# A change to a kernel

A Trainium2 kernel in raw Bass. Each change is traced through the code before it is run; then its result is given, and at the end why.

## The inputs

The reference program's inputs, by name, type and shape:

~~~text
L0_attn_x: float32 [1, 2048, 128]
L0_attn_phazor_init_re: float32 [128]
L0_attn_phazor_init_im: float32 [128]
L0_attn_phazor_angle: float32 [128]
L0_attn_ln_minus_ln_phazor_abs: float32 [128]
L0_attn_last_conv_re: float32 [128]
L0_attn_last_conv_im: float32 [128]
L0_attn_ln_phazor_scale: float32 [128]
L0_ffn_W_r: float32 [128, 128]
L0_ffn_W_k: float32 [128, 128]
L0_ffn_W_v: float32 [128, 128]
L0_ffn_mu_r: float32 [128]
L0_ffn_mu_k: float32 [128]
L1_attn_norm_g: float32 [128]
L1_attn_norm_b: float32 [128]
L1_attn_f_Win: float32 [512, 128]
L1_attn_f_convw: float32 [256, 1, 4]
L1_attn_f_convb: float32 [256]
L1_attn_f_Wx: float32 [40, 256]
L1_attn_f_Wdt: float32 [256, 8]
L1_attn_f_bdt: float32 [256]
L1_attn_f_Alog: float32 [256, 16]
L1_attn_f_D: float32 [256]
L1_attn_f_Wout: float32 [128, 256]
L1_attn_b_Win: float32 [512, 128]
L1_attn_b_convw: float32 [256, 1, 4]
L1_attn_b_convb: float32 [256]
L1_attn_b_Wx: float32 [40, 256]
L1_attn_b_Wdt: float32 [256, 8]
L1_attn_b_bdt: float32 [256]
L1_attn_b_Alog: float32 [256, 16]
L1_attn_b_D: float32 [256]
L1_attn_b_Wout: float32 [128, 256]
L1_ffn_ln1_g: float32 [128]
L1_ffn_ln1_b: float32 [128]
L1_ffn_ln2_g: float32 [128]
L1_ffn_ln2_b: float32 [128]
L1_ffn_wq: float32 [128, 128]
L1_ffn_bq: float32 [128]
L1_ffn_wk: float32 [128, 128]
L1_ffn_bk: float32 [128]
L1_ffn_wv: float32 [128, 128]
L1_ffn_bv: float32 [128]
L1_ffn_wo: float32 [128, 128]
L1_ffn_bo: float32 [128]
L1_ffn_gate_w: float32 [128, 8]
L1_ffn_gate_b: float32 [8]
L1_ffn_w1: float32 [8, 128, 512]
L1_ffn_b1: float32 [8, 512]
L1_ffn_w2: float32 [8, 512, 128]
L1_ffn_b2: float32 [8, 128]
~~~

## The kernel

This version passes the check below. Parts that the changes do not touch are left out, as marked.

~~~python
from contextlib import ExitStack
import numpy as np
import concourse.bass as bass
from concourse import mybir
F32 = mybir.dt.float32
BF16 = mybir.dt.bfloat16
I32 = mybir.dt.int32
ALU = mybir.AluOpType
ACT = mybir.ActivationFunctionType
AX = mybir.AxisListType
P = 128
T = 2048
NT = T // P
CH = 512
NCH = T // CH
TPC = CH // P
EPS = 1e-5
TWO_PI = 2 * np.pi
SIN_SCALE = 6.283185
ROUND = 12582912.0
NH, HD = 16, 8
NE, NF = 8, 512
NFB = NF // P
DI, NS, KC, DR = 256, 16, 4, 8
NB = DI // P
VECS = ["init_re", "init_im", "angle", "lnml", "lc_re", "lc_im", "ln_scale", "mu_r", "mu_k",
# ... lines 27 to 34 stand in the diff
    def enter_sem(self, nc, name):
        handle = nc.alloc_semaphore(name=name)
        self.sems.append(handle)
        return handle
    def end_stage(self, nc):
        nc.clear_and_free_semaphores(self.sems)
        nc.all_engine_barrier()
        self.sems = []
def natural(dram):
    return dram.rearrange("o (i p) d -> p (o i) d", p=P)
def layer0_stage(nc, S, dr):
    with ExitStack() as ctx:
        def sb(name, shape, dt=F32):
            return ctx.enter_context(nc.sbuf_tensor(name, shape, dt))
        def sem(name):
            return S.enter_sem(nc, name)
        X = sb("l0_x", [P, NT, P])
        XN = sb("l0_xn", [P, NT, P])
# ... lines 53 to 74 left out
        W = sb("l0_w", [P, 3, P])
        sc = sb("l0_sc", [P, 16])
        (decay, dec_s, r_abs, gate, freq, a_re, a_im, na_im, l_re, l_im, tmp1, tmp2, in_re, in_im, tmp3,
         _) = [sc[:, i:i + 1] for i in range(16)]
        ident_w = S.ident
        banks = S.banks
        x_in = [sem(f"l0_x_in{q}") for q in range(4)]
        vec_in, w_in = sem("l0_vec_in"), sem("l0_w_in")
        pool_c, dve_c, act_c = sem("l0_pool_chain"), sem("l0_dve_chain"), sem("l0_act_chain")
        ident_ready = sem("l0_ident_ready")
        tok_ready = sem("l0_tok_ready")
        decay_ready, decs_ready, rabs_ready = sem("l0_decay"), sem("l0_decs"), sem("l0_rabs")
# ... lines 87 to 94 left out
        block = ctx.enter_context(nc.Block())
        def V(name):
            return S.vec[:, VCOL[name]:VCOL[name] + 1]
        @block.sync
        def _(sp):
            sp.dma_start(S.vec[:, :], dr["vecs"]).then_inc(vec_in, 16)
            for q in range(4):
                sp.dma_start(X[:, 4 * q:4 * q + 4, :], natural(dr["x"])[:, 4 * q:4 * q + 4, :]).then_inc(x_in[q], 16)
            sp.dma_start(W[:, :, :], dr["w_mix"].rearrange("m c d -> c m d")).then_inc(w_in, 16)
            sp.wait_ge(w_in, 16)
        @block.gpsimd
        def _(pool):
# ... lines 107 to 111 left out
            pool.affine_select(out=S.ident[:, :], in_=S.ident[:, :], compare_op=ALU.not_equal, fill=1.0,
                               base=0, pattern=[[-1, P]], channel_multiplier=1).then_inc(ident_ready, 1)
# ... lines 114 to 159 left out
            def link(ins):
                count[0] += 1
                ins.then_inc(dve_c, 1)
                dve.wait_ge(dve_c, count[0])
# ... lines 164 to 303 left out
DM = DQ + 3
VW = 32
def attention_prep_stage(nc, S, dr):
    with ExitStack() as ctx:
        def sb(name, shape, dt=F32):
            return ctx.enter_context(nc.sbuf_tensor(name, shape, dt))
        def sem(name):
            return S.enter_sem(nc, name)
        W = sb("ap_w", [P, 3, P])
        bv = sb("ap_bv", [P, P])
        hn = sb("ap_hn", [P, T])
        rem = sb("ap_rem", [P, T])
        parts = sb("ap_parts", [P, 3, T], BF16)
        banks = S.banks
        w_in, dve_c = sem("ap_w_in"), sem("ap_dve_chain")
        ones_ready, ones_in = sem("ap_ones_ready"), sem("ap_ones_in")
        hn_ready, qk_psum, v_psum = sem("ap_hn"), sem("ap_qk_psum"), sem("ap_v_psum")
        f_ready, hi_ready, v_ready = sem("ap_f"), sem("ap_hi"), sem("ap_v")
        rem1_ready, parts_ready = sem("ap_rem1"), sem("ap_parts_ready")
        stored = [sem("ap_stored_q"), sem("ap_stored_k")]
        block = ctx.enter_context(nc.Block())
        def V(name):
            return S.vec[:, VCOL[name]:VCOL[name] + 1]
# ... lines 327 to 341 left out
        def _(pool):
            pool.memset(S.ones[:, :], 1.0).then_inc(ones_ready, 1)
        @block.scalar
        def _(act):
            for w, bias in enumerate(("bq", "bk")):
                if w:
                    act.wait_ge(parts_ready, w)
                    act.wait_ge(stored[0], 16)
                for c in range(NCH):
                    act.wait_ge(qk_psum, NCH * w + c + 1)
                    act.activation(rem[:, c * CH:(c + 1) * CH], banks[4 * w + c][:, :], ACT.Identity,
                                   bias=V(bias)).then_inc(f_ready, 1)
                act.wait_ge(f_ready, NCH * (w + 1))
                act.activation(parts[:, 0, :], rem[:, :], ACT.Copy).then_inc(hi_ready, 1)
# ... lines 356 to 358 left out
            def link(ins):
                count[0] += 1
                ins.then_inc(dve_c, 1)
                dve.wait_ge(dve_c, count[0])
# ... lines 363 to 391 left out
def attention_stage(nc, S, dr):
    with ExitStack() as ctx:
        def sb(name, shape, dt=F32):
            return ctx.enter_context(nc.sbuf_tensor(name, shape, dt))
        def sem(name):
            return S.enter_sem(nc, name)
# ... lines 398 to 414 left out
        o_bank, ring = S.banks[4], S.banks[5:8]
        loaded = [[sem(f"at_loaded{g}{jp}") for jp in range(HG // 2)] for g in range(NG)]
        mrow_in = sem("at_mrow_in")
        ring_full, ring_free = sem("at_ring_full"), sem("at_ring_free")
        neg_ready, split, m3_ready = sem("at_neg"), sem("at_split"), sem("at_m3")
# ... lines 420 to 422 left out
        block = ctx.enter_context(nc.Block())
# ... lines 424 to 669 left out
def attention_out_stage(nc, S, dr):
    with ExitStack() as ctx:
        def sb(name, shape, dt=F32):
            return ctx.enter_context(nc.sbuf_tensor(name, shape, dt))
        def sem(name):
            return S.enter_sem(nc, name)
        W = sb("ao_w", [P, P])
# ... lines 677 to 679 left out
        w_in, oT_psum, oT_ready, proj_done, dve_c = (sem("ao_w_in"), sem("ao_oT_psum"), sem("ao_oT_ready"),
                                                     sem("ao_proj"), sem("ao_dve_chain"))
        nat_ready = sem("ao_nat_ready")
        banks = S.banks
        block = ctx.enter_context(nc.Block())
        @block.sync
        def _(sp):
            sp.dma_start(W[:, :], dr["wo"]).then_inc(w_in, 16)
            sp.dma_start(bo[:, :], dr["bo"]).then_inc(w_in, 16)
            sp.wait_ge(w_in, 32)
        @block.scalar
        def _(act):
            for c in range(NCH):
                act.wait_ge(oT_psum, c + 1)
                act.activation(oT[:, c * CH:(c + 1) * CH], banks[c][:, :], ACT.Copy).then_inc(oT_ready, 1)
        @block.tensor
        def _(pe):
            for c in range(NCH):
                pe.wait_ge(nat_ready, c + 1)
                for i in range(TPC):
                    mm = pe.transpose(banks[c][:, P * i:P * (i + 1)], nat[:, TPC * c + i, :], S.ident[:, :])
                mm.then_inc(oT_psum, 1)
            pe.wait_ge(w_in, 32)
            for c in range(NCH):
                pe.wait_ge(oT_ready, c + 1)
                for i in range(TPC):
                    t = TPC * c + i
                    mm = pe.matmul(banks[4 + c][:, P * i:P * (i + 1)], oT[:, P * t:P * (t + 1)], W[:, :],
                                   start=True, stop=True)
                mm.then_inc(proj_done, 1)
        @block.vector
        def _(dve):
            for c in range(NCH):
                tiles = slice(TPC * c, TPC * (c + 1))
                dve.tensor_copy(nat[:, tiles, :].rearrange("p i (g d) -> p g i d", g=NG),
                                S.v[:, :, tiles, :]).then_inc(nat_ready, 1)
            dve.wait_ge(w_in, 32)
            for c in range(NCH):
# ... lines 718 to 720 left out
                dve.tensor_tensor(x2, x2, banks[4 + c][:, :].rearrange("p (i d) -> p i d", d=P), ALU.add).then_inc(dve_c, 1)
                dve.wait_ge(dve_c, 3 * c + 1)
                dve.tensor_tensor(x2, x2, bo[:, :].unsqueeze(1).to_broadcast([P, TPC, P]), ALU.add).then_inc(dve_c, 1)
                dve.wait_ge(dve_c, 3 * c + 2)
                dve.tensor_tensor(r, r, x2, ALU.add).then_inc(dve_c, 1)
def attention(nc, S, dr):
    with ExitStack() as ctx:
        S.qk_dram = [nc.dram_tensor(f"{n}_parts", [3, P, T], BF16).ap() for n in "qk"]
        S.v = ctx.enter_context(nc.sbuf_tensor("at_v", [P, NG, NT, HG * HD], F32))[:, :, :, :]
        S.identb = ctx.enter_context(nc.sbuf_tensor("identb", [P, P], BF16))
        with ExitStack() as big:
            S.qs = big.enter_context(nc.sbuf_tensor("at_qs", [P, 2, HG * T], BF16))
            S.ks = big.enter_context(nc.sbuf_tensor("at_ks", [P, 2, HG * T], BF16))
            S.qm = big.enter_context(nc.sbuf_tensor("at_qm", [P, 2, HG // 2 * T], BF16))
            S.km = big.enter_context(nc.sbuf_tensor("at_km", [P, 2, HG // 2 * T], BF16))
            with ExitStack() as c2:
                S.ones = c2.enter_context(nc.sbuf_tensor("at_ones", [3, T], BF16))
                attention_prep_stage(nc, S, dr)
                S.end_stage(nc)
            attention_stage(nc, S, dr)
            S.end_stage(nc)
# ... lines 742 to 748 stand in the diff
        def sb(n, shape, dt=F32):
            return ctx.enter_context(nc.sbuf_tensor(f"mp{name}_{n}", shape, dt))
# ... lines 751 to 889 stand in the diff
        def sb(n, shape, dt=F32):
# ... lines 891 to 981 stand in the diff
    with ExitStack() as ctx:
        def sem(n):
            return S.enter_sem(nc, f"mo{name}_{n}")
        w_out = ctx.enter_context(nc.sbuf_tensor(f"mo{name}_w", [P, NB, P], F32))
        nat = ctx.enter_context(nc.sbuf_tensor(f"mo{name}_nat", [P, NCH, CH], F32))
        w_load, out_psum, nat_ready, turned, added = sem("w_load"), sem("psum"), sem("nat_ready"), sem("turned"), sem("added")
        banks = S.banks
        block = ctx.enter_context(nc.Block())
        @block.sync
        def _(sp):
            sp.dma_start(w_out[:, :, :], dr["w_out"][d].rearrange("(b p) e -> p b e", p=P)).then_inc(w_load, 16)
            sp.wait_ge(w_load, 16)
        @block.tensor
        def _(pe):
            pe.wait_ge(w_load, 16)
            for c in range(NCH):
                for i in range(TPC):
                    t = TPC * c + i
                    for b in range(NB):
                        mm = pe.matmul(banks[c][:, P * i:P * (i + 1)], S.zs[:, b, P * t:P * (t + 1)], w_out[:, b, :],
                                       start=(b == 0), stop=(b == NB - 1))
                mm.then_inc(out_psum, 1)
# ... lines 1004 to 1008 left out
        def _(act):
            if d:
                for c in range(NCH):
                    act.wait_ge(out_psum, c + 1)
                    act.activation(nat[:, c, :], banks[c], ACT.Copy).then_inc(nat_ready, 1)
        @block.vector
        def _(dve):
            for c in range(NCH):
                if d == 0:
                    dve.wait_ge(out_psum, c + 1)
                    r = S.res[:, TPC * c:TPC * (c + 1), :]
                    dve.tensor_tensor(r, r, banks[c].rearrange("p (i d) -> p i d", d=P), ALU.add).then_inc(added, 1)
                else:
                    dve.wait_ge(turned, c + 1)
                    for i in range(TPC):
                        r = S.res[:, NT - 1 - (TPC * c + i), :]
                        dve.tensor_tensor(r, r, banks[4 + c][:, P * i:P * (i + 1)], ALU.add).then_inc(added, 1)
def mamba(nc, S, dr):
# ... lines 1027 to 1044 stand in the diff
    with ExitStack() as ctx:
        def sb(n, shape, dt=F32):
            return ctx.enter_context(nc.sbuf_tensor(f"xp_{n}", shape, dt))
        def sem(n):
            return S.enter_sem(nc, f"xp_{n}")
        st6, mv = sb("st6", [P, NT, 6]), sb("mv", [P, NT, 2])
        lnv, rstd = sb("lnv", [P, NT]), sb("rstd", [P, NT])
        xn = sb("xn", [P, NT, P])
# ... lines 1053 to 1056 left out
        banks = S.banks
        w_load, rank_ready, dve_c, act_c = sem("w_load"), sem("rank"), sem("dve_chain"), sem("act_chain")
        var_ready, rstd_ready, xn_ready, xn_psum, hn_ready = sem("var"), sem("rstd"), sem("xn_r"), sem("xn_psum"), sem("hn_r")
        lg_psum, oh_ready, ohT_psum, ohT_ready, b2_psum = sem("lg_psum"), sem("oh_r"), sem("ohT_psum"), sem("ohT_r"), sem("b2_psum")
        block = ctx.enter_context(nc.Block())
        def V(n):
            return S.vec[:, VCOL[n]:VCOL[n] + 1]
        @block.sync
        def _(sp):
            sp.dma_start(gw[:, :], dr["gate_w"]).then_inc(w_load, 16)
            sp.dma_start(gb[:, :], dr["gate_b"]).then_inc(w_load, 16)
            sp.dma_start(b2[:, :], dr["b2"]).then_inc(w_load, 16)
            sp.wait_ge(w_load, 48)
        @block.gpsimd
        def _(pool):
            pool.iota(rank_i[:, :], pattern=[[-1, NE]], base=NE, channel_multiplier=0).then_inc(rank_ready, 1)
        @block.scalar
        def _(act):
            act.wait_ge(var_ready, 1)
            act.activation(lnv[:, :], lnv[:, :], ACT.Ln).then_inc(act_c, 1)
            act.wait_ge(act_c, 1)
            act.activation(rstd[:, :], lnv[:, :], ACT.Exp, scale=-0.5).then_inc(rstd_ready, 1)
            for c in range(NCH):
                act.wait_ge(xn_psum, c + 1)
                act.activation(S.hn2[:, c * CH:(c + 1) * CH], banks[c], ACT.Identity, bias=V("ln2_b"),
                               scale=V("ln2_g")).then_inc(hn_ready, 1)
            for c in range(NCH):
                act.wait_ge(ohT_psum, c + 1)
                act.activation(ohT[:, c * CH:(c + 1) * CH], banks[c][0:NE, :], ACT.Copy).then_inc(ohT_ready, 1)
        @block.vector
        def _(dve):
            count = [0]
            def link(ins):
                count[0] += 1
                ins.then_inc(dve_c, 1)
                dve.wait_ge(dve_c, count[0])
            for i in range(NT):
                last = dve.bn_stats(st6[:, i, :], S.xn1[:, i, :])
            link(last)
            for i in range(NT):
                last = dve.bn_aggr(mv[:, i, :], st6[:, i, :])
# ... lines 1098 to 1146 left out
def moe_stage(nc, S, dr):
    with ExitStack() as ctx:
        def sb(n, shape, dt=F32):
            return ctx.enter_context(nc.sbuf_tensor(f"xe_{n}", shape, dt))
        def sem(n):
            return S.enter_sem(nc, f"xe_{n}")
        w1, w2, b1 = sb("w1", [P, 2, NF]), sb("w2", [P, 2, NFB, P]), sb("b1", [P, 2, NFB])
        mid = sb("mid", [P, 2, NFB, CH])
        banks = S.banks
        w_load = [sem("w_load0"), sem("w_load1")]
        mid_psum, mid_ready, y_psum, added = sem("mid_psum"), sem("mid_ready"), sem("y_psum"), sem("added")
        block = ctx.enter_context(nc.Block())
# ... lines 1159 to 1173 left out
        def _(act):
            with act.Fori(0, NP) as ep:
                for par in range(2):
                    for c in range(NCH):
                        step = NCH * par + c
                        act.wait_ge(y_psum, ep * (2 * NCH) + (step + 1))
                        for f in range(NFB):
                            act.wait_ge(mid_psum, ep * (2 * NCH * NFB) + (NFB * step + f + 1))
                            act.activation(mid[:, c % 2, f, :], banks[f], ACT.Relu,
                                           bias=b1[:, par, f:f + 1]).then_inc(mid_ready, 1)
        @block.vector
        def _(dve):
            dve.sem_inc(added, 2)
            with dve.Fori(0, NP) as ep:
                for par in range(2):
                    for c in range(NCH):
                        step = NCH * par + c
                        dve.wait_ge(y_psum, ep * (2 * NCH) + (step + 3))
                        for i in range(TPC):
                            t = TPC * c + i
                            ins = dve.scalar_tensor_tensor(
# ... lines 1195 to 1200 left out
        def _(pe):
# ... lines 1202 to 1209 left out
            def output(ep, par, c):
# ... lines 1211 to 1213 left out
                for i in range(TPC):
                    for f in range(NFB):
                        mm = pe.matmul(banks[4 + c % 2][:, P * i:P * (i + 1)], mid[:, c % 2, f, P * i:P * (i + 1)],
                                       w2[:, par, f, :], start=(f == 0), stop=(f == NFB - 1))
                mm.then_inc(y_psum, 1)
            with pe.Fori(0, NP) as ep:
                for par in range(2):
                    for c in range(NCH):
                        if c == 0:
                            pe.wait_ge(w_load[par], ep * 48 + 48)
                        hidden(ep, par, c)
                        if par or c:
                            output(ep, *divmod(NCH * par + c - 1, NCH))
                output(ep, 1, NCH - 1)
def moe(nc, S, dr):
    with ExitStack() as ctx:
        S.hn2 = ctx.enter_context(nc.sbuf_tensor("x_hn2", [P, T], F32))
        S.oh = ctx.enter_context(nc.sbuf_tensor("x_oh", [P, NT, NE], F32))
        moe_prep_stage(nc, S, dr)
        S.end_stage(nc)
        moe_stage(nc, S, dr)
        S.end_stage(nc)
def build(nc, dr, out, upto=9):
    with ExitStack() as ctx:
        S = Shared()
        S.sems = []
        S.ident = ctx.enter_context(nc.sbuf_tensor("ident", [P, P], F32))
        S.flip = ctx.enter_context(nc.sbuf_tensor("flip", [P, P], F32))
        S.vec = ctx.enter_context(nc.sbuf_tensor("vec", [P, NV], F32))
        S.res = ctx.enter_context(nc.sbuf_tensor("res", [P, NT, P], F32))
        S.xn1 = ctx.enter_context(nc.sbuf_tensor("xn1", [P, NT, P], F32))
        S.xh = ctx.enter_context(nc.sbuf_tensor("xh", [P, 2, T], F32))
        psum = ctx.enter_context(nc.psum_tensor("psum", [P, 8 * CH], F32))
        S.psum = psum
        S.banks = [psum[:, i * CH:(i + 1) * CH] for i in range(8)]
        S.sc01, S.sc23 = psum[:, 0:2 * CH], psum[:, 2 * CH:4 * CH]
        layer0_stage(nc, S, dr)
        S.end_stage(nc)
# ... lines 1252 to 1255 left out
            def _(sp):
                sp.dma_start(natural(out), S.res[:, :, :]).then_inc(out_done, 16)
                sp.wait_ge(out_done, 16)
STAGES = [attention, mamba, moe]
def pack(inputs):
    a = {k: np.asarray(v) for k, v in inputs.items()}
    out = {"x": a["L0_attn_x"]}
    col = {"init_re": a["L0_attn_phazor_init_re"], "init_im": a["L0_attn_phazor_init_im"],
           "angle": a["L0_attn_phazor_angle"], "lnml": a["L0_attn_ln_minus_ln_phazor_abs"],
           "lc_re": a["L0_attn_last_conv_re"], "lc_im": a["L0_attn_last_conv_im"],
           "ln_scale": a["L0_attn_ln_phazor_scale"], "mu_r": a["L0_ffn_mu_r"], "mu_k": a["L0_ffn_mu_k"],
           "norm_g": a["L1_attn_norm_g"], "norm_b": a["L1_attn_norm_b"], "bq": a["L1_ffn_bq"], "bk": a["L1_ffn_bk"]}
    for n in ("ln1_g", "ln1_b", "ln2_g", "ln2_b"):
        col[n] = a[f"L1_ffn_{n}"]
    for d in "fb":
        for b in range(NB):
# ... lines 1272 to 1281 stand in the diff
    for n in ("wq", "wk", "wv", "wo", "gate_w"):
        out[n] = a[f"L1_ffn_{n}"]
# ... lines 1284 to 1298 stand in the diff
    from concourse.bass_utils import run_bass_kernel_spmd
    nc = bacc.Bacc("TRN2", target_bir_lowering=False, num_devices=1)
    arrays = pack(inputs)
    dr = {k: nc.dram_tensor(f"in_{k}", v.shape, mybir.dt.from_np(v.dtype), kind="ExternalInput").ap()
          for k, v in arrays.items()}
    out = nc.dram_tensor("out_0", (1, T, P), F32, kind="ExternalOutput").ap()
    build(nc, dr, out)
    r = run_bass_kernel_spmd(nc, [{f"in_{k}": v for k, v in arrays.items()}], core_ids=[0])
    return r.results[0]["out_0"]
~~~

## The check

Each version is built for the chip and then run in the instruction-level simulator with its race detector on. The run must end, and the outputs must be finite and agree with the reference within bounds. A version can fail by a data race, a semaphore race, a deadlock, NaN or inf, wrong values, a read of memory that it has not written, or a refusal by the build. The simulator fills memory that was never written with NaN and refuses most reads of bytes that still belong to an earlier tile. The race detector takes semaphore waits and drains, with what follows from them, as order. Queue order serves between TensorE's matmuls and transposes, except in the row-tile case below; on another engine it does not order a compute instruction's write after an earlier compute instruction's read, whatever the distance. It also counts as data races, when nothing orders them, two engines on one PSUM bank and 32-partition quadrant, reads included; two matmuls from different row tiles of one tiling mode into one bank and quadrant; and two Pool instructions in which different Q7 cores both read or both write the same 16 partitions, the cores being counted from each operand's start partition. A wait on an engine's compute instruction covers its earlier compute instructions. Most reads of SBUF or PSUM bytes last written under another tensor's name are refused, padding included.

## Change 1, to the kernel above

~~~diff
--- before.py
+++ after.py
@@ -27,8 +27,6 @@
         "norm_g", "norm_b", "ln1_g", "ln1_b", "ln2_g", "ln2_b", "bq", "bk"]
 for _d in "fb":
     VECS += [f"{_d}_{n}{b}" for n in ("convb", "bdt", "D") for b in range(NB)]
-    VECS += [f"{_d}_convw{b}{k}" for b in range(NB) for k in range(KC)]
-    VECS += [f"{_d}_Alog{b}_{s}" for b in range(NB) for s in range(NS)]
 VCOL = {n: i for i, n in enumerate(VECS)}
 NV = len(VECS)
 class Shared:
@@ -742,7 +740,11 @@
         attention_out_stage(nc, S, dr)
         S.end_stage(nc)
 BC = 2 * NS
-BC3 = 3 * BC
+GC = 32
+SP4 = P // GC
+NQ = NS // SP4
+NJ = P // GC
+NTILE = (DI // GC) * NQ
 def mamba_prep_stage(nc, S, dr, d):
     name = "fb"[d]
     with ExitStack() as ctx:
@@ -751,139 +753,150 @@
         def sem(n):
             return S.enter_sem(nc, f"mp{name}_{n}")
         w_in_sb = sb("w_in", [P, 2 * DI])
-        w_x = sb("w_x", [P, NB, BC3 + DR])
+        taps = sb("taps", [P, KC, DI])
+        w_x = sb("w_x", [P, NB, BC + DR])
         w_dt = sb("w_dt", [P, DI])
-        xm = sb("xm", [P, T])
-        up = sb("up", [P, NB, T + KC - 1])
-        rem = xm
-        soft = up
-        mid = sb("mid", [P, T], BF16)
-        dtr = sb("dtr", [P, T])
-        banks, lo4, hi4 = S.banks, S.psum[:, 0:T], S.psum[:, T:2 * T]
-        w_load = sem("w_load")
-        pad_ready, xm_ready, dve_c, act_c, pool_c = sem("pad"), sem("xm_r"), sem("dve_chain"), sem("act_chain"), sem("pool_chain")
-        u_psum, u_out, z_psum, z_out = sem("u_psum"), sem("u_out"), sem("z_psum"), sem("z_out")
-        conv_ready, u_ready = sem("conv"), sem("u_ready")
-        xd_psum, hi_ready, dtr_ready, split_done = sem("xd_psum"), sem("hi"), sem("dtr_r"), sem("split")
-        dt_psum, relu_ready, soft_ready, aexp_ready = sem("dt_psum"), sem("relu"), sem("soft"), sem("aexp")
-        exp_ready = sem("exp_ready")
+        xm = sb("xm", [P, KC - 1 + T])
+        bcx = sb("bcx", [BC + DR, T])
+        soft, dt, dtu = sb("soft", [P, NB, T]), sb("dt", [P, NB, T]), sb("dtu", [P, NB, T])
+        ring = S.banks
+        R = len(ring)
+        w_load, taps_in, alog_in = sem("w_load"), sem("taps_in"), sem("alog_in")
+        pad_ready, xm_ready, taps_ready, consts = sem("pad"), sem("xm_r"), sem("taps_r"), sem("consts")
+        ring_full, ring_free = sem("ring_full"), sem("ring_free")
+        exp_ready, ln_ready, dt_ready, dtu_ready = sem("exp_r"), sem("ln_r"), sem("dt_r"), sem("dtu_r")
+        bc_stored, dt_stored, dtu_stored = sem("bc_st"), sem("dt_st"), sem("dtu_st")
+        aexp_ready = sem("aexp")
         block = ctx.enter_context(nc.Block())
+        UZ = 2 * NB * NCH
+        ORDER = [("x", 0)]
+        for c in range(NCH):
+            if c + 1 < NCH:
+                ORDER.append(("x", c + 1))
+            ORDER += [("d", c, b) for b in range(NB)]
+        USE = {key: UZ + n for n, key in enumerate(ORDER)}
         def V(n):
             return S.vec[:, VCOL[n]:VCOL[n] + 1]
+        def cols(c):
+            return slice(c * CH, (c + 1) * CH)
         @block.sync
         def _(sp):
+            for k in range(KC):
+                sp.dma_start(taps[:, k, :], dr["taps"][d, k:k + 1, :].to_broadcast([P, DI])).then_inc(taps_in, 16)
             sp.dma_start(w_in_sb[:, :], dr["w_in"][d]).then_inc(w_load, 16)
             sp.dma_start(w_x[:, :, :], dr["w_x"][d].rearrange("(b p) e -> p b e", p=P)).then_inc(w_load, 16)
-            sp.dma_start(w_dt[BC3:BC3 + DR, :], dr["w_dt"][d]).then_inc(w_load, 16)
-            sp.wait_ge(w_load, 48)
+            sp.dma_start(w_dt[BC:BC + DR, :], dr["w_dt"][d]).then_inc(w_load, 16)
+            sp.dma_start(S.aneg[:, :], dr["alog"][d]).then_inc(alog_in, 16)
+            for c in range(NCH):
+                sp.wait_ge(ring_free, USE["x", c] + 1)
+                sp.dma_start(S.bc_dram[:, cols(c)], bcx[0:BC, cols(c)]).then_inc(bc_stored, 16)
+            for c in range(NCH):
+                sp.wait_ge(dt_ready, c + 1)
+                sp.dma_start(S.dt_dram.rearrange("(b p) t -> p b t", p=P)[:, :, cols(c)],
+                             dt[:, :, cols(c)]).then_inc(dt_stored, 16)
+                sp.wait_ge(dtu_ready, c + 1)
+                sp.dma_start(S.dtu_dram.rearrange("(b p) t -> p b t", p=P)[:, :, cols(c)],
+                             dtu[:, :, cols(c)]).then_inc(dtu_stored, 16)
+            sp.wait_ge(alog_in, 16)
+            sp.wait_ge(bc_stored, 16 * NCH)
+            sp.wait_ge(dt_stored, 16 * NCH)
+            sp.wait_ge(dtu_stored, 16 * NCH)
         @block.gpsimd
         def _(pool):
-            pool.memset(up[:, :, 0:KC - 1], 0.0).then_inc(pad_ready, 1)
-            if d == 0:
-                pool.memset(S.sel[:, :], 0.0).then_inc(pool_c, 1)
-                sel = S.sel[:, :].rearrange("k (j m) -> k j m", m=P)
-                for r in range(3):
-                    pool.wait_ge(pool_c, r + 1)
-                    pool.affine_select(out=sel, in_=sel, compare_op=ALU.not_equal, fill=1.0, base=-BC * r,
-                                       pattern=[[-1, BC], [0, P]], channel_multiplier=1).then_inc(pool_c, 1)
+            pool.memset(xm[:, 0:KC - 1], 0.0).then_inc(pad_ready, 1)
+            for c in range(NCH):
+                pool.wait_ge(dt_ready, c + 1)
+                pool.tensor_tensor(dtu[:, :, cols(c)], dt[:, :, cols(c)], S.u[:, :, cols(c)],
+                                   ALU.mult).then_inc(dtu_ready, 1)
         @block.scalar
         def _(act):
-            for b in range(NB):
-                act.wait_ge(u_psum, b + 1)
-                act.activation(up[:, b, KC - 1:KC - 1 + T], (lo4, hi4)[b], ACT.Copy).then_inc(u_out, 1)
-            for b in range(NB):
-                act.wait_ge(z_psum, b + 1)
-                act.activation(S.zs[:, b, :], (lo4, hi4)[b], ACT.Silu).then_inc(z_out, 1)
-            for b in range(NB):
-                act.wait_ge(conv_ready, b + 1)
-                act.activation(S.u[:, b, :], S.dt[:, b, :], ACT.Silu).then_inc(u_ready, 1)
-            act.wait_ge(xd_psum, 1)
-            act.activation(dtr[BC3:BC3 + DR, :], S.psum[BC3:BC3 + DR, 0:T], ACT.Copy).then_inc(dtr_ready, 1)
-            act.wait_ge(dtr_ready, 1)
-            act.activation(S.bc[:, :], S.psum[0:BC3, 0:T], ACT.Copy).then_inc(hi_ready, 1)
-            a0 = VCOL[f"{name}_Alog0_0"]
-            act.activation(S.aneg[:, :], S.vec[:, a0:a0 + NB * NS], ACT.Exp).then_inc(aexp_ready, 1)
-            for b in range(NB):
-                act.wait_ge(dt_psum, b + 1)
-                sf = soft[:, b, 0:T]
-                act.activation(sf, (hi4, lo4)[b], ACT.Abs, bias=V(f"{name}_bdt{b}")).then_inc(act_c, 1)
-            for b in range(NB):
-                sf = soft[:, b, 0:T]
-                act.wait_ge(act_c, b + 1)
-                act.activation(sf, sf, ACT.Exp, scale=-1.0).then_inc(exp_ready, 1)
-            for b in range(NB):
-                sf = soft[:, b, 0:T]
-                act.wait_ge(exp_ready, b + 1)
-                act.activation(sf, sf, ACT.Ln, bias=1.0).then_inc(soft_ready, 1)
+            use = 0
+            for c in range(NCH):
+                for b in range(NB):
+                    act.wait_ge(ring_full, use + 1)
+                    act.activation(S.u[:, b, cols(c)], ring[use % R], ACT.Silu, bias=V(f"{name}_convb{b}"))\
+                        .then_inc(ring_free, 1)
+                    use += 1
+                for b in range(NB):
+                    act.wait_ge(ring_full, use + 1)
+                    act.activation(S.zs[:, b, cols(c)], ring[use % R], ACT.Silu).then_inc(ring_free, 1)
+                    use += 1
+            act.wait_ge(alog_in, 16)
+            act.activation(S.aneg[:, :], S.aneg[:, :], ACT.Exp).then_inc(aexp_ready, 1)
+            for key in ORDER:
+                act.wait_ge(ring_full, use + 1)
+                if key[0] == "x":
+                    act.activation(bcx[:, cols(key[1])], ring[use % R][0:BC + DR, :], ACT.Copy).then_inc(ring_free, 1)
+                else:
+                    _, c, b = key
+                    act.activation(soft[:, b, cols(c)], ring[use % R], ACT.Abs, bias=V(f"{name}_bdt{b}"))
+                    act.activation(dt[:, b, cols(c)], ring[use % R], ACT.Relu, bias=V(f"{name}_bdt{b}"))\
+                        .then_inc(ring_free, 1)
+                    if b == NB - 1:
+                        act.wait_ge(ring_free, use + 1)
+                        act.activation(soft[:, :, cols(c)], soft[:, :, cols(c)], ACT.Exp, scale=-1.0).then_inc(exp_ready, 1)
+                use += 1
+            for c in range(NCH):
+                act.wait_ge(exp_ready, c + 1)
+                act.activation(soft[:, :, cols(c)], soft[:, :, cols(c)], ACT.Ln, bias=1.0).then_inc(ln_ready, 1)
         @block.vector
         def _(dve):
-            count = [0]
-            def link(ins):
-                count[0] += 1
-                ins.then_inc(dve_c, 1)
-                dve.wait_ge(dve_c, count[0])
-            dve.tensor_scalar(xm[:, :], S.xh[:, d, :], V("norm_g"), V("norm_b"), ALU.mult, ALU.add).then_inc(xm_ready, 1)
+            for c in range(NCH):
+                dve.tensor_scalar(xm[:, KC - 1 + c * CH:KC - 1 + (c + 1) * CH], S.xh[:, d, cols(c)], V("norm_g"), V("norm_b"),
+                                  ALU.mult, ALU.add).then_inc(xm_ready, 1)
+                if c == 0:
+                    dve.wait_ge(taps_in, 16 * KC)
+                    dve.wait_ge(w_load, 48)
+                    dve.tensor_tensor(taps[:, :, :], taps[:, :, :],
+                                      w_in_sb[:, 0:DI].unsqueeze(1).to_broadcast([P, KC, DI]), ALU.mult).then_inc(taps_ready, 1)
             for b in range(NB):
-                link(dve.tensor_scalar(S.diag[:, b, :], S.ident[:, :], V(f"{name}_D{b}"), None, ALU.mult))
-            dve.wait_ge(pad_ready, 1)
-            for b in range(NB):
-                dve.wait_ge(u_out, b + 1)
-                acc = S.dt[:, b, :]
-                link(dve.tensor_scalar(acc, up[:, b, 0:T], V(f"{name}_convw{b}0"), V(f"{name}_convb{b}"),
-                                       ALU.mult, ALU.add))
-                for k in range(1, KC):
-                    ins = dve.scalar_tensor_tensor(out=acc, in0=up[:, b, k:k + T], scalar=V(f"{name}_convw{b}{k}"),
-                                                   in1=acc, op0=ALU.mult, op1=ALU.add)
-                    if k < KC - 1:
-                        link(ins)
-                    else:
-                        ins.then_inc(conv_ready, 1)
-            dve.wait_ge(hi_ready, 1)
-            link(dve.tensor_tensor(rem[0:BC3, :], S.psum[0:BC3, 0:T], S.bc[:, :], ALU.subtract))
-            dve.tensor_copy(S.bc[BC:2 * BC, :], rem[BC:2 * BC, :])
-            link(dve.tensor_copy(mid[2 * BC:BC3, :], rem[2 * BC:BC3, :]))
-            dve.tensor_tensor(S.bc[2 * BC:BC3, :], rem[2 * BC:BC3, :], mid[2 * BC:BC3, :],
-                              ALU.subtract).then_inc(split_done, 1)
+                dve.tensor_scalar(S.diag[:, b, :], S.ident[:, :], V(f"{name}_D{b}"), None, ALU.mult).then_inc(consts, 1)
+            for s in range(SP4):
+                rows = slice(GC * s, GC * (s + 1))
+                dve.tensor_copy(S.stack[rows, :], S.ident[rows, rows]).then_inc(consts, 1)
             dve.wait_ge(aexp_ready, 1)
-            link(dve.tensor_scalar(S.aneg[:, :], S.aneg[:, :], -1.0, None, ALU.mult))
-            for b in range(NB):
-                dve.wait_ge(act_c, b + 1)
-                dve.tensor_scalar(S.dt[:, b, :], (hi4, lo4)[b], V(f"{name}_bdt{b}"), 0.0, ALU.add,
-                                  ALU.max).then_inc(relu_ready, 1)
-            for b in range(NB):
-                dve.wait_ge(relu_ready, b + 1)
-                dve.wait_ge(soft_ready, b + 1)
-                link(dve.tensor_tensor(S.dt[:, b, :], S.dt[:, b, :], soft[:, b, 0:T], ALU.add))
-                link(dve.tensor_tensor(S.dtu[:, b, :], S.dt[:, b, :], S.u[:, b, :], ALU.mult))
+            dve.tensor_scalar(S.aneg[:, :], S.aneg[:, :], -1.0, None, ALU.mult).then_inc(consts, 1)
+            for c in range(NCH):
+                dve.wait_ge(ring_free, USE["d", c, NB - 1] + 1)
+                dve.wait_ge(ln_ready, c + 1)
+                dve.tensor_tensor(dt[:, :, cols(c)], dt[:, :, cols(c)], soft[:, :, cols(c)], ALU.add).then_inc(dt_ready, 1)
         @block.tensor
         def _(pe):
+            use = 0
             pe.wait_ge(w_load, 48)
-            pe.wait_ge(xm_ready, 1)
-            for which, done, free in ((0, u_psum, None), (1, z_psum, u_out)):
+            pe.wait_ge(taps_ready, 1)
+            pe.wait_ge(pad_ready, 1)
+            for c in range(NCH):
+                pe.wait_ge(xm_ready, c + 1)
                 for b in range(NB):
-                    if free is not None:
-                        pe.wait_ge(free, b + 1)
-                    for c in range(NCH):
-                        col = DI * which + P * b
-                        mm = pe.matmul(banks[4 * b + c], w_in_sb[:, col:col + P], xm[:, c * CH:(c + 1) * CH],
-                                       start=True, stop=True)
-                    mm.then_inc(done, 1)
-            pe.wait_ge(z_out, 1)
-            pe.wait_ge(u_ready, NB)
-            for c in range(NCH):
+                    if use >= R:
+                        pe.wait_ge(ring_free, use - R + 1)
+                    for k in range(KC):
+                        mm = pe.matmul(ring[use % R], taps[:, k, P * b:P * (b + 1)], xm[:, c * CH + k:(c + 1) * CH + k],
+                                       start=(k == 0), stop=(k == KC - 1))
+                    mm.then_inc(ring_full, 1)
+                    use += 1
                 for b in range(NB):
-                    mm = pe.matmul(banks[c][0:BC3 + DR, :], w_x[:, b, :], S.u[:, b, c * CH:(c + 1) * CH],
-                                   start=(b == 0), stop=(b == NB - 1))
-            mm.then_inc(xd_psum, 1)
-            pe.wait_ge(dtr_ready, 1)
-            pe.wait_ge(z_out, NB)
-            for b in range(NB):
-                if b:
-                    pe.wait_ge(split_done, 1)
-                for c in range(NCH):
-                    mm = pe.matmul(banks[(4, 0)[b] + c], w_dt[BC3:BC3 + DR, P * b:P * (b + 1)],
-                                   dtr[BC3:BC3 + DR, c * CH:(c + 1) * CH], start=True, stop=True)
-                mm.then_inc(dt_psum, 1)
+                    if use >= R:
+                        pe.wait_ge(ring_free, use - R + 1)
+                    pe.matmul(ring[use % R], w_in_sb[:, DI + P * b:DI + P * (b + 1)],
+                              xm[:, KC - 1 + c * CH:KC - 1 + (c + 1) * CH], start=True, stop=True).then_inc(ring_full, 1)
+                    use += 1
+            for key in ORDER:
+                pe.wait_ge(ring_free, use - R + 1)
+                if key[0] == "x":
+                    c = key[1]
+                    pe.wait_ge(ring_free, 2 * NB * c + NB)
+                    for b in range(NB):
+                        mm = pe.matmul(ring[use % R][0:BC + DR, :], w_x[:, b, :], S.u[:, b, cols(c)],
+                                       start=(b == 0), stop=(b == NB - 1))
+                else:
+                    _, c, b = key
+                    pe.wait_ge(ring_free, USE["x", c] + 1)
+                    mm = pe.matmul(ring[use % R], w_dt[BC:BC + DR, P * b:P * (b + 1)], bcx[BC:BC + DR, cols(c)],
+                                   start=True, stop=True)
+                mm.then_inc(ring_full, 1)
+                use += 1
 def mamba_scan_stage(nc, S, dr, d):
     name = "fb"[d]
     with ExitStack() as ctx:
@@ -891,91 +904,168 @@
             return ctx.enter_context(nc.sbuf_tensor(f"ms{name}_{n}", shape, dt))
         def sem(n):
             return S.enter_sem(nc, f"ms{name}_{n}")
-        inject = sb("inject", [P, 2, NB, CH])
-        crow = sb("crow", [P, 2, CH])
-        hc = sb("hc", [P, 2, NB, CH])
-        b_bank, c_bank, y_bank, decay = S.banks[0:2], S.banks[2:4], S.banks[4:6], S.banks[6:8]
-        b_spread, injected, c_spread, c_copied = sem("b_spread"), sem("injected"), sem("c_spread"), sem("c_copied")
-        decay_ready, scanned, weighted, summed = sem("decay_r"), sem("scanned"), sem("weighted"), sem("summed")
-        y_free = sem("y_free")
-        NK = NCH * NS
+        PB = NQ * NJ
+        PC = NB * PB
+        NK = NCH * PC
+        ND, NI, NH2 = 3, 4, 3
+        def at(k):
+            c, rest = divmod(k, PC)
+            b, rest = divmod(rest, PB)
+            return (c, b) + divmod(rest, NJ)
+        def on_pool(k):
+            c, b, q, j = at(k)
+            return j == 0 or (j == 2 and q % 2 == 1)
+        pool_tiles = [k for k in range(PC) if on_pool(k)]
+        NP_ = len(pool_tiles)
+        by_pool = [0]
+        for k in range(NK):
+            by_pool.append(by_pool[-1] + on_pool(k))
+        by_dve = [k - n for k, n in enumerate(by_pool)]
+        dts, dus = sb("dts", [P, 2, NJ, CH]), sb("dus", [P, 2, NJ, CH])
+        bs, cs = sb("bs", [P, 2, NQ, CH]), sb("cs", [P, 2, NQ, CH])
+        inject = sb("inject", [P, NI, CH])
+        hp = sb("hp", [P, NP_, CH])
+        last = sb("last", [P, PC])
+        hc = sb("hc", [P, 2, NJ, CH])
+        decay, hv, y_bank = S.banks[0:3], S.banks[3:6], S.banks[6:8]
+        dt_in, du_in = [sem("dt_in0"), sem("dt_in1")], [sem("du_in0"), sem("du_in1")]
+        bc_in = [sem("bc_in0"), sem("bc_in1")]
+        decay_ready, injected, scanned, kept = sem("decay_r"), sem("injected"), sem("scanned"), sem("kept")
+        pool_weighed, dve_weighed, summed, y_free = sem("pool_w"), sem("dve_w"), sem("summed"), sem("y_free")
         block = ctx.enter_context(nc.Block())
-        def cols(k):
-            return slice((k // NS) * CH, (k // NS + 1) * CH)
+        def cols(c):
+            return slice(c * CH, (c + 1) * CH)
+        @block.sync
+        def _(sp):
+            for i in range(NCH * NB):
+                c, b = divmod(i, NB)
+                if i >= 2:
+                    sp.wait_ge(decay_ready, PB * (i - 1))
+                    sp.wait_ge(injected, PB * (i - 1))
+                rows = slice(P * b, P * (b + 1))
+                for s in range(SP4):
+                    part = slice(GC * s, GC * (s + 1))
+                    sp.dma_start(dts[part, i % 2, :, :], S.dt_dram[rows, cols(c)].rearrange("(j p) t -> p j t", p=GC))\
+                        .then_inc(dt_in[i % 2], 16)
+                    sp.dma_start(dus[part, i % 2, :, :], S.dtu_dram[rows, cols(c)].rearrange("(j p) t -> p j t", p=GC))\
+                        .then_inc(du_in[i % 2], 16)
+                if b == 0:
+                    if c >= 2:
+                        sp.wait_ge(injected, PC * (c - 1))
+                        sp.wait_ge(pool_weighed, by_pool[PC * (c - 1)])
+                        sp.wait_ge(dve_weighed, by_dve[PC * (c - 1)])
+                    for s in range(SP4):
+                        part = slice(GC * s, GC * (s + 1))
+                        for t, off in ((bs, 0), (cs, NS)):
+                            sp.dma_start(t[part, c % 2, :, :],
+                                         S.bc_dram[off:off + NS, cols(c)].rearrange("(o q s) t -> s o q t", o=1, s=SP4)[s]
+                                         .to_broadcast([GC, NQ, CH])).then_inc(bc_in[c % 2], 16)
+            for par in range(2):
+                sp.wait_ge(dt_in[par], 16 * SP4 * NCH * NB // 2)
+                sp.wait_ge(du_in[par], 16 * SP4 * NCH * NB // 2)
+                sp.wait_ge(bc_in[par], 16 * 2 * SP4 * NCH // 2)
         @block.scalar
         def _(act):
+            def keep(k):
+                if k >= 0 and not on_pool(k) and k + PC < NK:
+                    act.wait_ge(dve_weighed, by_dve[k] + 1)
+                    act.activation(last[:, k % PC:k % PC + 1], hv[by_dve[k] % NH2][:, CH - 1:CH], ACT.Copy)\
+                        .then_inc(kept, 1)
             for k in range(NK):
-                n = k % NS
-                for b in range(NB):
-                    if k >= 1:
-                        act.wait_ge(scanned, NB * (k - 1) + b + 1)
-                    act.activation(decay[b], S.dt[:, b, cols(k)], ACT.Exp,
-                                   scale=S.aneg[:, NS * b + n:NS * b + n + 1]).then_inc(decay_ready, 1)
-                act.wait_ge(c_spread, k + 1)
-                if k >= 2:
-                    act.wait_ge(weighted, NB * (k - 1))
-                act.activation(crow[:, k % 2, :], c_bank[k % 2], ACT.Copy).then_inc(c_copied, 1)
+                c, b, q, j = at(k)
+                i = k // PB
+                if k % PB == 0:
+                    act.wait_ge(dt_in[i % 2], 16 * SP4 * (i // 2 + 1))
+                if k >= ND:
+                    act.wait_ge(scanned, k - ND + 1)
+                n = NQ * (NJ * b + j) + q
+                act.activation(decay[k % ND], dts[:, i % 2, j, :], ACT.Exp, scale=S.aneg[:, n:n + 1]).then_inc(decay_ready, 1)
+                keep(k - 2)
+            keep(NK - 2)
+            keep(NK - 1)
         @block.vector
         def _(dve):
-            def gate(c):
-                dve.wait_ge(summed, NS * (c + 1))
-                for b in range(NB):
-                    gated = S.zs[:, b, c * CH:(c + 1) * CH]
-                    dve.tensor_tensor(gated, gated, y_bank[b], ALU.mult).then_inc(y_free, 1)
+            def weigh(k):
+                if k < 0 or on_pool(k):
+                    return
+                c, b, q, j = at(k)
+                r = k // NJ
+                dve.wait_ge(scanned, k + 1)
+                dve.wait_ge(bc_in[c % 2], 16 * 2 * SP4 * (c // 2 + 1))
+                if r >= 2:
+                    dve.wait_ge(summed, r - 1)
+                dve.tensor_tensor(hc[:, r % 2, j, :], hv[by_dve[k] % NH2], cs[:, c % 2, q, :], ALU.mult).then_inc(dve_weighed, 1)
+            def gate(i):
+                c, b = divmod(i, NB)
+                dve.wait_ge(summed, NQ * (i + 1))
+                gated = S.zs[:, b, cols(c)]
+                dve.tensor_tensor(gated, gated, y_bank[i % 2], ALU.mult).then_inc(y_free, 1)
             for k in range(NK):
-                c, n = divmod(k, NS)
-                dve.wait_ge(b_spread, k + 1)
-                if k >= 2:
-                    dve.wait_ge(scanned, NB * (k - 1))
-                dve.tensor_tensor(inject[:, k % 2, :, :], S.dtu[:, :, cols(k)],
-                                  b_bank[k % 2].unsqueeze(1).to_broadcast([P, NB, CH]), ALU.mult).then_inc(injected, 1)
-                for b in range(NB):
-                    dve.wait_ge(decay_ready, NB * k + b + 1)
-                    dve.wait_ge(injected, k + 1)
+                c, b, q, j = at(k)
+                dve.wait_ge(decay_ready, k + 1)
+                dve.wait_ge(injected, k + 1)
+                if on_pool(k):
+                    n = pool_tiles.index(k % PC)
+                    h = hp[:, n, :]
+                    before = h[:, CH - 1:CH]
                     if c:
-                        dve.wait_ge(weighted, NB * (k - NS) + b + 1)
-                        dve.wait_ge(scanned, NB * (k - NS) + b + 1)
-                    dve.tensor_tensor_scan(S.h[:, b, n, :], decay[b], inject[:, k % 2, b, :],
-                                           S.h[:, b, n, CH - 1:CH] if c else 0.0, ALU.mult, ALU.add).then_inc(scanned, 1)
-                if c and n == 0:
-                    gate(c - 1)
-            gate(NCH - 1)
+                        dve.wait_ge(scanned, k - PC + 1)
+                        dve.wait_ge(pool_weighed, by_pool[k - PC] + 1)
+                else:
+                    h = hv[by_dve[k] % NH2]
+                    before = last[:, k % PC:k % PC + 1]
+                    if by_dve[k] >= NH2:
+                        dve.wait_ge(dve_weighed, by_dve[k] - NH2 + 1)
+                        dve.wait_ge(kept, min(by_dve[k] - NH2 + 1, by_dve[NK - PC]))
+                    if c:
+                        dve.wait_ge(kept, by_dve[k - PC] + 1)
+                dve.tensor_tensor_scan(h, decay[k % ND], inject[:, k % NI, :], before if c else 0.0,
+                                       ALU.mult, ALU.add).then_inc(scanned, 1)
+                weigh(k - 1)
+                if k % PB == 6 and k >= PB:
+                    gate(k // PB - 1)
+            weigh(NK - 1)
+            gate(NCH * NB - 1)
         @block.gpsimd
         def _(pool):
+            def weigh(k):
+                if k < 0 or not on_pool(k):
+                    return
+                c, b, q, j = at(k)
+                r = k // NJ
+                pool.wait_ge(scanned, k + 1)
+                if r >= 2:
+                    pool.wait_ge(summed, r - 1)
+                pool.tensor_tensor(hc[:, r % 2, j, :], hp[:, pool_tiles.index(k % PC), :], cs[:, c % 2, q, :],
+                                   ALU.mult).then_inc(pool_weighed, 1)
             for k in range(NK):
-                pool.wait_ge(c_copied, k + 1)
-                if k >= 2:
-                    pool.wait_ge(summed, k - 1)
-                for b in range(NB):
-                    pool.wait_ge(scanned, NB * k + b + 1)
-                    pool.tensor_tensor(hc[:, k % 2, b, :], S.h[:, b, k % NS, :], crow[:, k % 2, :],
-                                       ALU.mult).then_inc(weighted, 1)
+                c, b, q, j = at(k)
+                i = k // PB
+                if k % PB == 0:
+                    pool.wait_ge(du_in[i % 2], 16 * SP4 * (i // 2 + 1))
+                    pool.wait_ge(bc_in[c % 2], 16 * 2 * SP4 * (c // 2 + 1))
+                if k >= NI:
+                    pool.wait_ge(scanned, k - NI + 1)
+                pool.tensor_tensor(inject[:, k % NI, :], dus[:, i % 2, j, :], bs[:, c % 2, q, :], ALU.mult).then_inc(injected, 1)
+                weigh(k - NI + 1)
+            for k in range(NK - NI + 1, NK):
+                weigh(k)
         @block.tensor
         def _(pe):
-            def spread(k):
-                n = k % NS
-                if k >= 2:
-                    pe.wait_ge(injected, k - 1)
-                pe.matmul(b_bank[k % 2], S.sel[:, P * n:P * (n + 1)], S.bc[:, cols(k)],
-                          start=True, stop=True).then_inc(b_spread, 1)
-                if k >= 2:
-                    pe.wait_ge(c_copied, k - 1)
-                pe.matmul(c_bank[k % 2], S.sel[:, P * (NS + n):P * (NS + n + 1)], S.bc[:, cols(k)],
-                          start=True, stop=True).then_inc(c_spread, 1)
-            spread(0)
-            spread(1)
-            for k in range(NK):
-                c, n = divmod(k, NS)
-                if k + 2 < NK:
-                    spread(k + 2)
-                for b in range(NB):
-                    if n == 0:
-                        if c:
-                            pe.wait_ge(y_free, NB * (c - 1) + b + 1)
-                        pe.matmul(y_bank[b], S.diag[:, b, :], S.u[:, b, cols(k)], start=True, stop=False)
-                for b in range(NB):
-                    pe.wait_ge(weighted, NB * k + b + 1)
-                    mm = pe.matmul(y_bank[b], S.ident[:, :], hc[:, k % 2, b, :], start=False, stop=(n == NS - 1))
+            for r in range(NK // NJ):
+                i, q = divmod(r, NQ)
+                c, b = divmod(i, NB)
+                if q == 0:
+                    if i >= 2:
+                        pe.wait_ge(y_free, i - 1)
+                    for j in range(NJ):
+                        pe.matmul(y_bank[i % 2][GC * j:GC * (j + 1), :], S.diag[:, b, GC * j:GC * (j + 1)],
+                                  S.u[:, b, cols(c)], start=True, stop=False, tile_position=(0, GC * j))
+                pe.wait_ge(pool_weighed, by_pool[NJ * (r + 1)])
+                pe.wait_ge(dve_weighed, by_dve[NJ * (r + 1)])
+                for j in range(NJ):
+                    mm = pe.matmul(y_bank[i % 2][GC * j:GC * (j + 1), :], S.stack[:, :], hc[:, r % 2, j, :],
+                                   start=False, stop=(q == NQ - 1), tile_position=(0, GC * j))
                 mm.then_inc(summed, 1)
 def mamba_out_stage(nc, S, dr, d):
     name = "fb"[d]
@@ -1027,18 +1117,17 @@
     with ExitStack() as ctx:
         def sb(n, shape, dt=F32):
             return ctx.enter_context(nc.sbuf_tensor(f"m_{n}", shape, dt))
-        S.u, S.zs, S.dt, S.dtu = (sb(n, [P, NB, T]) for n in ("u", "zs", "dt", "dtu"))
-        S.bc = sb("bc", [BC3, T], BF16)
-        S.sel = sb("sel", [BC3, BC * P], BF16)
-        S.aneg = sb("aneg", [P, NB * NS])
+        S.u, S.zs = (sb(n, [P, NB, T]) for n in ("u", "zs"))
+        S.aneg = sb("aneg", [P, NTILE])
         S.diag = sb("diag", [P, NB, P])
+        S.stack = sb("stack", [P, GC])
+        S.dt_dram, S.dtu_dram = (nc.dram_tensor(f"m_{n}", [DI, T], F32).ap() for n in ("dt", "dtu"))
+        S.bc_dram = nc.dram_tensor("m_bc", [BC, T], F32).ap()
         for d in range(2):
             mamba_prep_stage(nc, S, dr, d)
             S.end_stage(nc)
-            with ExitStack() as c2:
-                S.h = c2.enter_context(nc.sbuf_tensor(f"m_h{d}", [P, NB, NS, CH], F32))
-                mamba_scan_stage(nc, S, dr, d)
-                S.end_stage(nc)
+            mamba_scan_stage(nc, S, dr, d)
+            S.end_stage(nc)
             mamba_out_stage(nc, S, dr, d)
             S.end_stage(nc)
 def moe_prep_stage(nc, S, dr):
@@ -1272,10 +1361,6 @@
             rows = slice(P * b, P * (b + 1))
             for n in ("convb", "bdt", "D"):
                 col[f"{d}_{n}{b}"] = a[f"L1_attn_{d}_{n}"][rows]
-            for k in range(KC):
-                col[f"{d}_convw{b}{k}"] = a[f"L1_attn_{d}_convw"][rows, 0, k]
-            for s in range(NS):
-                col[f"{d}_Alog{b}_{s}"] = a[f"L1_attn_{d}_Alog"][rows, s]
     out["b1"] = a["L1_ffn_b1"].reshape(NE, NFB, P).transpose(0, 2, 1)
     out["vecs"] = np.stack([col[n] for n in VECS], axis=1)
     out["w_mix"] = np.stack([a[f"L0_ffn_W_{n}"].T for n in "rkv"])
@@ -1284,15 +1369,18 @@
     for n in ("bv", "bo", "gate_b"):
         out[n] = np.broadcast_to(a[f"L1_ffn_{n}"][None, :], (P,) + a[f"L1_ffn_{n}"].shape)
     out["w1"], out["w2"], out["b2"] = a["L1_ffn_w1"], a["L1_ffn_w2"], a["L1_ffn_b2"]
-    w_in, w_x, w_dt, w_out = [], [], [], []
+    w_in, w_x, w_dt, w_out, taps, alog = [], [], [], [], [], []
     for d in "fb":
         w_in.append(a[f"L1_attn_{d}_Win"].T)
         wx = a[f"L1_attn_{d}_Wx"].T
-        bc = wx[:, DR:]
-        w_x.append(np.concatenate([bc, bc, bc, wx[:, :DR]], axis=1))
+        w_x.append(np.concatenate([wx[:, DR:], wx[:, :DR]], axis=1))
+        taps.append(a[f"L1_attn_{d}_convw"][:, 0, :].T)
+        al = a[f"L1_attn_{d}_Alog"].reshape(DI // GC, GC, NS // SP4, SP4)
+        alog.append(al.transpose(3, 1, 0, 2).reshape(P, NTILE))
         w_dt.append(a[f"L1_attn_{d}_Wdt"].T)
         w_out.append(a[f"L1_attn_{d}_Wout"].T)
     out["w_in"], out["w_x"], out["w_dt"], out["w_out"] = (np.stack(w) for w in (w_in, w_x, w_dt, w_out))
+    out["taps"], out["alog"] = np.stack(taps), np.stack(alog)
     return {k: np.ascontiguousarray(v) for k, v in out.items()}
 def kernel(**inputs):
     import concourse.bacc as bacc
~~~

### Trace

1. Hunks in order.
 - VECS loses the convw and Alog columns.
 - BC3 goes; GC=32, SP4=4, NQ=4, NJ=4, NTILE=32 arrive.
 - Prep is rewritten: an 8-bank `ring`, taps folded into the input matmul, `bcx`, and stores to three DRAM tensors.
 - Scan is rewritten: (state, channel) pairs on partitions, `decay` in banks 0-2, `hv` in 3-5, `y_bank` in 6-7, SBUF `dts`, `dus`, `bs`, `cs`, `inject`, `hp`, `last`, `hc`.
 - `mamba` drops S.dt, S.dtu, S.bc, S.sel and S.h, and adds S.stack and the DRAM tensors.
 - `pack` emits `taps` and `alog`.

2. Layout. `al.transpose(3, 1, 0, 2)` puts row 32s+p and column 4·jb+q; ACT reads `n = NQ * (NJ * b + j) + q`, the same column. State is 4q+s, and `"(o q s) t -> s o q t"` on 16 rows gives q outer and s inner, which agrees. `w_x` now holds B, C, then dt rank: rows 0-15, 16-31 and 32-39 of `bcx`. `w_dt` lies on partitions 32-39, as does the moving slice `bcx[BC:BC + DR]`. The layout is consistent.

3. Conv folding. `taps` becomes w_in × convw after `taps_in` 64 and `w_load` 48, both full totals. The matmul for chunk c, tap k reads xm columns 512c+k to 512c+511+k, the last being 512c+514; chunk c is written through 512c+514. Columns 0-2 are Pool's zeros, behind `pad_ready`. Taps k=0..3 accumulate, and Silu adds convb. The old pad was zero in u, and a zero xm gives zero u. The values agree.

4. Prep ring. Uses 0-15 are u,u,z,z per chunk; USE x0=16, x1=17, d00=18, d01=19, x2=20, and the last use is 27. ACT alone increments `ring_free`, once per use, because the Abs carries none. Use 8 waits for 1; use 16 waits for 9 and then for 4c+2=2, which covers both u writes of chunk 0. x3 needs 14 for u, and its ring wait is larger. Each d matmul waits for its x copy (17 for c=0). Could ACT free a bank before Abs has read it? The increment is on the later Relu, and a wait on it covers the Abs. The in-place Exp waits `use + 1`, covering both soft halves; Ln waits `exp_ready`. Bank reuse between the K=128 matmuls and the row-32 matmuls always goes through `ring_free`, so no two row tiles meet in a bank.

5. Prep outputs. DVE adds after `ring_free` and `ln_ready`, Pool multiplies after `dt_ready` (S.u follows through the ACT chain), and SP stores after each. SP's last waits are 64 for each of the three stores, so the DRAM bytes are written before scan reads them. S.aneg goes DMA, `alog_in`, Exp, `aexp_ready`, DVE ×-1. Nobody waits on `consts`; is the last DVE write open at the next stage? `end_stage` holds an all-engine barrier, and passing stages end with an unwaited DVE increment, such as `added`. No cycle appears: DVE finishes xm before it waits on `aexp_ready`, and SP issues the alog load before its waits.

6. Operands. Scan takes one PSUM input (`decay`) and one SBUF input, and writes fp32 to PSUM or SBUF; `weigh` on DVE reads one PSUM tensor. The Trainium skill's PSUM page allows VectorE one PSUM tensor input. Pool touches only SBUF: `inject`, `dus`, `bs`, `hp`, `cs`, `hc`. `S.stack` is copied block by block within one quadrant and fully written.

7. Scan loads. PB=16, PC=32, NK=128. Block i fills slot i%2; i=2 waits for `decay_ready` 16 and `injected` 16, which ends reads of block 0. Each block adds 64 to `dt_in[i%2]`; ACT at k=32 waits 128. Block 2's loads start only after ACT has met 64, so the counts do not mix. `bc_in` gets 8 DMAs, 128 per chunk; chunk 2 waits for `injected` 32, `pool_weighed` 12 and `dve_weighed` 20. Final waits of 256 match all three kinds.

8. Scan counts. on_pool holds for j=0 always and j=2 with q odd: 6 per block, 12 per chunk, NP_=12; DVE keeps 20. `decay[k % 3]` is rewritten after `scanned` k-2, meaning tile k-3 is scanned. `inject[k % 4]` waits `scanned` k-3, so tile k-4 is done.

9. `hv` reuse. DVE ordinal m reuses the bank of m-3 after `dve_weighed` m-2 and `kept` min(m-2, 60). ACT's keep count is exactly the 60 DVE tiles with k+32<128, so the cap is right. ACT's read of the last column waits for that tile's weigh, so the two engines never hold one bank together. `last[k % PC]` is read by scan k after `kept` by_dve[k-32]+1, and keep(k) rewrites it only after the weigh of k. `hp` waits on `scanned` and `pool_weighed` of tile k-32.

10. Deadlock? DVE at tile k, with m-3 at tile k' ≤ k-3, needs keep(k'), issued by ACT after decay k'+2 ≤ k-1; that decay needs only scan k'-1. keep(k') needs weigh(k'), issued at DVE trip k'+1. weigh in row r needs `summed` r-1, thus tiles below 4(r-1); Pool weighs its last of those, tile 4r-5 at most, in trip 4r-2, already past since `injected` led. gate(i) at k=16(i+1)+6 needs rows through 4i+3; Pool weighs tile 16i+15 at trip 16(i+1)+2. For i=0 that is k=22 against Pool trip 18. PE needs y_free i-1, from gate(i-2) at k=16(i-1)+6, earlier than its demand. The tail closes too: Pool weighs 125-127 after its loop, and DVE does weigh(127) and then gate(7). No cycle.

11. PE output. Four matmuls write 32-partition quadrants of one bank, row tile 0 throughout, column tiles 0, 32, 64, 96 matching the output partitions. The PSUM page says that the zero region is the bank × quadrants written, so each j's start=True clears only its own bits; q=0..3 accumulate, with stop at q=3. `hc[r % 2]` waits `summed` r-1, so row r-2 has been read. `gate` reads bank i%2 only after all of block i, and PE rewrites it after y_free.

12. Space: scan holds 16+16+16+16+8+24+16 KiB plus `last`, with about 66 KiB outside, well under 208 KiB; prep is smaller.

13. Forecast: no fault was found. The riskiest access is the ACT read of `hv`'s last column against DVE's rewrite of that bank; `dve.wait_ge(kept, min(by_dve[k] - NH2 + 1, by_dve[NK - PC]))` closes it. What remains is whether the builder takes the column-tiled fp32 matmuls. The version is expected to pass.

Verdict before the run: it passes the check (chance of passing: 83 in 100).

### Result

The version passed the check.

## Why change 1 passed

A near version failed with a data race:

~~~text
PsumBankConflict: PSUM bank conflict (core 0): DVE READ(psum) and the earlier Activation READ(psum) both use PSUM bank 3, partitions 0-31, and nothing orders them: the earlier instruction is Activation instruction #622 and engine DVE is only synchronized with Activation instructions through #620.
Prior Instruction I-9771 : ACT Activation wait:S[msf_scanned]>=2 out=[dt.float32@msf_last_set+1:[[32, 128], [1, 1]]] in=[dt.float32@psum_set+2047:[[4096, 128], [1, 1]], 0, 1, 0] func=ActivationFunctionType.Copy  update:S[msf_kept]++1
[cut]
~~~

From that version to this one:

~~~diff
--- before.py
+++ after.py
@@ -908,5 +908,5 @@
         PC = NB * PB
         NK = NCH * PC
-        ND, NI, NH2 = 3, 4, 2
+        ND, NI, NH2 = 3, 4, 3
         def at(k):
             c, rest = divmod(k, PC)
@@ -928,5 +928,5 @@
         last = sb("last", [P, PC])
         hc = sb("hc", [P, 2, NJ, CH])
-        decay, hv, y_bank = S.banks[0:ND], S.banks[3:5], S.banks[5:7]
+        decay, hv, y_bank = S.banks[0:3], S.banks[3:6], S.banks[6:8]
         dt_in, du_in = [sem("dt_in0"), sem("dt_in1")], [sem("du_in0"), sem("du_in1")]
         bc_in = [sem("bc_in0"), sem("bc_in1")]
@@ -969,5 +969,5 @@
             def keep(k):
                 if k >= 0 and not on_pool(k) and k + PC < NK:
-                    act.wait_ge(scanned, k + 1)
+                    act.wait_ge(dve_weighed, by_dve[k] + 1)
                     act.activation(last[:, k % PC:k % PC + 1], hv[by_dve[k] % NH2][:, CH - 1:CH], ACT.Copy)\
                         .then_inc(kept, 1)
~~~

The risky place is a DVE tile's `hv` bank. DVE's scan writes it, `weigh` reads all of it on DVE, and ACT's `keep` copies its last column into `last`. In `keep`, `act.wait_ge(dve_weighed, by_dve[k] + 1)` puts ACT's read after DVE's read. The scan that reuses the bank then waits on `kept`, so DVE returns only after ACT has left.

In the near version `keep` waited only `act.wait_ge(scanned, k + 1)`, so both readers were released by the same scan. The message shows ACT's side of this. ACT's copy waits `S[msf_scanned]>=2`, which is k=1, the first DVE tile. It reads psum column 2047, which is 3·512+511, the last column of bank 3. DVE's read is unordered with Activation #622. The DVE instruction is not printed; it is likely `weigh(1)`, since a later tile in that bank waits on `kept`.

The deciding rule is in the check and in the Trainium skill's PSUM page: two engines on one bank and 32-partition quadrant collide, reads included. The page measured ScalarE-read with VectorE-read raising `PSUM_COLLISION`. The pass shows the simulator's order only; the chip was not run.

The trace in hindsight. Step 9 decided it: ACT's column read waits for that tile's `weigh`. Step 13 names the same ACT read as the riskiest, but pairs it with DVE's rewrite, which `kept` orders; the pair that failed in the near version is ACT's read and DVE's read, which the wait on `dve_weighed` orders.

Two claims in step 10 are false. "Pool weighs tile 16i+15 at trip 16(i+1)+2": that tile has j=3, so it is DVE's. Pool's last tile of block i is 16i+14, weighed at trip 16(i+1)+1, so for i=0 the trip is 17, not 18. "Pool weighs 125-127 after its loop": only 126 satisfies `on_pool`; 125 and 127 return at once. Neither changes the finding that no cycle forms.

The result settles step 13's open doubt: the build takes the column-tiled fp32 matmuls.

To carry over. When a PSUM tile gains a second reading engine, check that the two reads are ordered with each other and not merely both after the write, since two engines reading one bank and quadrant also collide.
